# A change to a kernel

A Trainium2 kernel in Tile for eight cores. Each change is traced through the code before it is run; then its result is given, and at the end why.

## The inputs

From the reference program:

~~~python
kernel_name = 'mk_adaln_d2_jaxref_r4_4881b5'
~~~

The reference program's inputs, by name, type and shape, before any split over the cores:

~~~text
L0_attn_query: bfloat16 [4, 1024, 256]
L0_attn_Wq: bfloat16 [256, 256]
L0_attn_bq: bfloat16 [256]
L0_attn_Wk: bfloat16 [256, 256]
L0_attn_bk: bfloat16 [256]
L0_attn_Wv: bfloat16 [256, 256]
L0_attn_bv: bfloat16 [256]
L0_attn_Wo: bfloat16 [256, 256]
L0_attn_bo: bfloat16 [256]
L0_attn_conv_w: bfloat16 [16, 16, 3]
L0_attn_conv_b: bfloat16 [16]
L0_ffn_W_fc: bfloat16 [1024, 256]
L0_ffn_W_proj: bfloat16 [256, 1024]
L0_c: bfloat16 [4, 256]
L0_wmod: bfloat16 [256, 1536]
L1_attn_Wq: bfloat16 [256, 256]
L1_attn_bq: bfloat16 [256]
L1_attn_Wk: bfloat16 [256, 256]
L1_attn_bk: bfloat16 [256]
L1_attn_Wv: bfloat16 [256, 256]
L1_attn_bv: bfloat16 [256]
L1_attn_Wu: bfloat16 [256, 256]
L1_attn_bu: bfloat16 [256]
L1_attn_Wo: bfloat16 [256, 256]
L1_attn_bo: bfloat16 [256]
L1_attn_scale: bfloat16 [256]
L1_ffn_Wg: bfloat16 [256, 8]
L1_ffn_W1: bfloat16 [8, 256, 512]
L1_ffn_W2: bfloat16 [8, 256, 512]
L1_ffn_W3: bfloat16 [8, 512, 256]
L1_c: bfloat16 [4, 256]
L1_wmod: bfloat16 [256, 1536]
~~~

## The kernel

This version passes the check below. Parts that the changes do not touch are left out, as marked.

~~~python
import numpy as np
from concourse import mybir
import concourse.bass as bass
from concourse.masks import make_identity
F32 = mybir.dt.float32
F16 = mybir.dt.float16
BF = mybir.dt.bfloat16
FR = mybir.dt.float32r
A = mybir.ActivationFunctionType
O = mybir.AluOpType
AX = mybir.AxisListType.X
THETA = None
def _spike_count(y):
    mem, s = 0.0, 0
    for _ in range(5):
        r = 1.0 if mem > 1.0 else 0.0
        mem = 0.9 * mem + y - r
        s += mem > 1.0
    return s
def _thresholds():
    th = []
    for j in range(1, 6):
        lo, hi = 0.0, 4.0
        for _ in range(80):
            mid = 0.5 * (lo + hi)
            if _spike_count(mid) >= j:
                hi = mid
            else:
                lo = mid
        th.append(lo)
    return th
def input_shard_spec():
    b = ("core_a", "core_b")
    return {
        "L0_attn_query": (b, None, None),
        "L0_c": (b, None),
        "L1_c": (b, None),
        "L0_attn_Wv": ("hbm", None),
        "L0_attn_bv": ("hbm",),
        "L0_attn_conv_w": ("hbm", None, None),
    }
def kernel(tc, ins, outs):
    nc = tc.nc
    out = outs[0]
    pe, act, dve, pool, sp = nc.tensor, nc.scalar, nc.vector, nc.gpsimd, nc.sync
    pid = nc.partition_id()
    hf = pid % 2
    table = np.zeros((8, 4), np.float32)
    for r in range(8):
        table[r] = [r % 2, 1 - r % 2, -(1 - r % 2), 0]
    flag_dram = nc.inline_tensor(table, name="flag_table")
    with (
        tc.sbuf_pool(name="const", bufs=1) as cp,
        tc.sbuf_pool(name="main", bufs=1) as mp,
        tc.sbuf_pool(name="work", bufs=2) as wp,
    ):
        _body(tc, nc, ins, outs[0], pid, hf, flag_dram, cp, mp, wp)
def _body(tc, nc, ins, out, pid, hf, flag_dram, cp, mp, wp):
    pe, act, dve, pool, sp = nc.tensor, nc.scalar, nc.vector, nc.gpsimd, nc.sync
    x_in = ins["L0_attn_query"]
    orecv = cp.tile([128, 8, 512], BF, name="orecv")
    srecv = cp.tile([128, 8, 256], BF, name="srecv")
    yrecv = [cp.tile([128, 8, 512], BF, name="yrecv%d" % i) for i in range(2)]
    kcm = tc.sbuf_pool(name="attk", bufs=1)
    kp = kcm.__enter__()
    scm = tc.sbuf_pool(name="stage0", bufs=1)
    s0 = scm.__enter__()
    xt = mp.tile([128, 8, 256], BF, name="xt")
    sp.dma_start(out=xt[:, 0:4, :], in_=x_in[0, bass.ds(hf * 512, 512), :].rearrange("(j p) e -> p j e", p=128))
    sp.dma_start(out=xt[:, 4:8, :], in_=x_in[0, bass.ds(512 - hf * 512, 512), :].rearrange("(j p) e -> p j e", p=128))
    def load(name, shape, src, eng=sp, dtype=BF, pool_=cp):
        t = pool_.tile(shape, dtype, name=name)
        eng.dma_start(out=t[:], in_=src)
        return t
    def stash(dst, src, eng=sp):
        eng.dma_start(out=dst, in_=src)
        return dst
    def part(t, lo_, a):
        return lambda f: t[:].rearrange("p r f -> p (r f)")[:, lo_ : lo_ + a * f].rearrange("p (a f) -> p a f", a=a)
    c0 = load("c0", [128, 2], ins["L0_c"][0].rearrange("(a p) -> p a", p=128))
    wm0 = stash(part(orecv, 0, 2)(1536), ins["L0_wmod"][:, :].rearrange("(a p) f -> p a f", p=128))
    wq = load("wq", [128, 2, 256], ins["L0_attn_Wq"][:, :].rearrange("(a p) f -> p a f", p=128), act, pool_=s0)
    wk = load("wk", [128, 2, 256], ins["L0_attn_Wk"][:, :].rearrange("(a p) f -> p a f", p=128), act, pool_=s0)
    wv = load("wv", [128, 256], ins["L0_attn_Wv"][:, :], act, pool_=s0)
    flg = cp.tile([128, 4], F32, name="flg")
    sp.dma_start(out=flg[:], in_=flag_dram[bass.ds(pid, 1), :].broadcast_to([128, 4]))
    cw = load("cw", [16, 8, 3], ins["L0_attn_conv_w"][:, :, :].rearrange("o h t -> h o t"))
    bq0 = load("bq0", [128, 2], ins["L0_attn_bq"][:].rearrange("(a p) -> p a", p=128))
    bk0 = load("bk0", [128, 2], ins["L0_attn_bk"][:].rearrange("(a p) -> p a", p=128))
    bv0 = load("bv0", [1, 128], ins["L0_attn_bv"][:].rearrange("(a p) -> a p", a=1))
    bo0 = load("bo0", [1, 256], ins["L0_attn_bo"][:].rearrange("(a p) -> a p", a=1))
    wo = s0.tile([128, 2, 256], BF, name="wo")
    wo_src = ins["L0_attn_Wo"]
    sp.dma_start(out=wo[:, :, 0:128], in_=wo_src[:, bass.ds(hf * 128, 128)].rearrange("(a p) f -> p a f", p=128))
    sp.dma_start(out=wo[:, :, 128:256], in_=wo_src[:, bass.ds(128 - hf * 128, 128)].rearrange("(a p) f -> p a f", p=128))
    wfc = stash(part(yrecv[0], 0, 8)(256), ins["L0_ffn_W_fc"][:, :].rearrange("(a p) f -> p a f", p=128))
    wpj = stash(part(yrecv[0], 2048, 2)(1024), ins["L0_ffn_W_proj"][:, :].rearrange("(a p) f -> p a f", p=128))
    c1 = load("c1", [128, 2], ins["L1_c"][0].rearrange("(a p) -> p a", p=128))
    wm1 = stash(part(yrecv[1], 0, 2)(1536), ins["L1_wmod"][:, :].rearrange("(a p) f -> p a f", p=128))
# ... lines 100 to 105 left out
    bvu1 = cp.tile([1, 512], BF, name="bvu1")
    sp.dma_start(out=bvu1[:, 0:256], in_=ins["L1_attn_bv"][:].rearrange("(a p) -> a p", a=1))
    sp.dma_start(out=bvu1[:, 256:512], in_=ins["L1_attn_bu"][:].rearrange("(a p) -> a p", a=1))
    bo1 = load("bo1", [1, 256], ins["L1_attn_bo"][:].rearrange("(a p) -> a p", a=1))
    wg = load("wg", [128, 2, 8], ins["L1_ffn_Wg"][:, :].rearrange("(a p) f -> p a f", p=128))
    mw1 = cp.tile([128, 8, 2, 512], BF, name="mw1")
    mw2 = cp.tile([128, 8, 2, 512], BF, name="mw2")
    mw3 = cp.tile([128, 8, 4, 256], BF, name="mw3")
    for h in range(2):
        e = slice(4 * h, 4 * h + 4)
        sp.dma_start(out=mw1[:, e], in_=ins["L1_ffn_W1"][e].rearrange("x (a p) f -> p x a f", p=128))
        sp.dma_start(out=mw2[:, e], in_=ins["L1_ffn_W2"][e].rearrange("x (a p) f -> p x a f", p=128))
        sp.dma_start(out=mw3[:, e], in_=ins["L1_ffn_W3"][e].rearrange("x (a p) f -> p x a f", p=128))
    id32 = cp.tile([128, 128], F32, name="id32")
    make_identity(nc, id32[:])
    id16 = cp.tile([128, 128], F16, name="id16")
    dve.tensor_copy(id16[:], id32[:])
    idb = cp.tile([128, 128], BF, name="idb")
    dve.tensor_copy(idb[:], id32[:])
    phalf = cp.tile([128, 8], F32, name="phalf")
    pool.memset(phalf[:], -0.5)
    ones_row = cp.tile([1, 128], BF, name="ones_row")
    pool.memset(ones_row[:], 1.0)
    sel = cp.tile([16, 256], BF, name="sel")
# ... lines 130 to 132 left out
    cmask = cp.tile([128, 128], F32, name="cmask")
    pool.memset(cmask[:], 1.0)
    pool.affine_select(out=cmask[:], in_=cmask[:], pattern=[[1, 128]], compare_op=O.is_ge, fill=0.0, base=0, channel_multiplier=-1)
    bmask = cp.tile([128, 4, 32], F32, name="bmask")
# ... lines 137 to 139 left out
    def rstd_of(var_ap, n, tag):
        v = wp.tile([128, 8], F32, name="rv_" + tag, tag="rv")
        r = wp.tile([128, 8], F32, name="rr_" + tag, tag="rr", bufs=4)
        pool.tensor_scalar(v[:, :n], var_ap, 1e-5, 1.0, op0=O.add, op1=O.mult)
        pool.tensor_tensor(r[:, :n], v[:, :n], phalf[:, :n], op=O.pow)
        return r
    def stats(src, mv):
        st = wp.tile([128, 6], F32, name="bst", tag="bst", bufs=4)
        dve.bn_stats(st[:], src)
        dve.bn_aggr(mv, st[:])
    def silu_col(c, tag):
        t = cp.tile([128, 2], F32, name="sct" + tag)
        cf = cp.tile([128, 2], F32, name="scf" + tag)
        s = cp.tile([128, 2], F32, name="scs" + tag)
        act.activation(t[:], c[:], A.Tanh, scale=0.5)
        dve.tensor_scalar(cf[:], c[:], 0.5, None, op0=O.mult)
        dve.scalar_tensor_tensor(s[:], t[:], 1.0, cf[:], op0=O.add, op1=O.mult)
        s16 = cp.tile([128, 2], F16, name="sch" + tag)
        dve.tensor_copy(s16[:], s[:])
        return s, s16
    def modulation(pp, c, wm, tag):
        s, s16 = silu_col(c, tag)
        pc = pp.tile([128, 8], F32, name="pc" + tag, tag="small")
        for i, v in enumerate((0, 1, 3, 4)):
            for hh in range(2):
                for k in range(2):
                    pe.matmul(pc[:, 2 * i + hh : 2 * i + hh + 1], lhsT=wm[:, k, v * 256 + hh * 128 : v * 256 + hh * 128 + 128],
                              rhs=s16[:, k : k + 1], start=k == 0, stop=k == 1)
        cols = cp.tile([128, 8], F32, name="cols" + tag)
        dve.tensor_copy(cols[:], pc[:])
        dve.tensor_scalar(cols[:, 2:4], pc[:, 2:4], 1.0, None, op0=O.add)
        dve.tensor_scalar(cols[:, 6:8], pc[:, 6:8], 1.0, None, op0=O.add)
        wgf = s0.tile([128, 2, 512], F32, name="wgf" + tag, tag="wgf", bufs=1)
        pool.tensor_copy(wgf[:, :, 0:256], wm[:, :, 512:768])
        pool.tensor_copy(wgf[:, :, 256:512], wm[:, :, 1280:1536])
        sb = s0.tile([128, 2, 128], F32, name="scb" + tag, tag="scb")
        for k in range(2):
            dve.tensor_copy(sb[:, k, :], s[:, k : k + 1].to_broadcast([128, 128]))
        pg = pp.tile([128, 512], F32, name="pg" + tag, tag="small")
        for k in range(2):
            pe.matmul(pg[:], lhsT=sb[:, k, :], rhs=wgf[:, k, :], start=k == 0, stop=k == 1)
        g = cp.tile([128, 512], F32, name="gate" + tag)
        ab = s0.tile([128, 512], F32, name="gab" + tag, tag="gab", bufs=1)
        act.activation(ab[:], pg[:], A.Abs, scale=2.0)
        dve.tensor_scalar(g[:], pg[:], 0.0, 0.5, op0=O.is_ge, op1=O.subtract)
        dve.scalar_tensor_tensor(g[:], ab[:], 0.5, g[:], op0=O.max, op1=O.mult)
        return cols, g
    hi = s0.tile([128, 2, 1024], F16, name="hi")
    lo = s0.tile([128, 2, 1024], F16, name="lo")
    QT = kp.tile([128, 2, 1024], FR, name="QT")
    Kp = kp.tile([128, 2, 2, 514], F32, name="Kp")
    V = kp.tile([128, 8, 8, 17], F16, name="V")
    pool.memset(V[:], 1.0)
    wqT = cp.tile([128, 2, 256], BF, name="wqT")
    wkT = cp.tile([128, 2, 256], BF, name="wkT")
    wvT = cp.tile([128, 2, 128], BF, name="wvT")
    wt = cp.tile([128, 2, 24], F32, name="wt")
    wfcT = cp.tile([128, 2, 1024], BF, name="wfcT")
    wpjT = cp.tile([128, 8, 256], BF, name="wpjT")
    woTg = cp.tile([128, 2, 256], F16, name="woTg")
    l1T = {n: cp.tile([128, 2, 256], BF, name="l1T" + n) for n in ("Wq", "Wk")}
    l1vuT = cp.tile([128, 2, 512], BF, name="l1vuT")
    l1oT = cp.tile([128, 2, 256], F16, name="l1oT")
    xb = mp.tile([128, 4, 256], F32, name="xb")
    with tc.psum_pool(name="ps0", bufs=2) as pp:
        def transw(dsts, blocks, copy):
            ps = pp.tile([128, 8, 128], BF, name="trw", tag="trw")
            for i, b in enumerate(blocks):
                pe.transpose(ps[:, i, :], b, idb[:])
            for d, sl in dsts:
                copy(d, ps[:, sl, :])
        def vcopy(d, s):
            dve.tensor_copy(d, s)
        def acopy(d, s):
            act.activation(d, s, A.Copy)
        transw([(wkT[:].rearrange("p k (a f) -> p (k a) f", a=2), slice(0, 4)), (wqT[:].rearrange("p k (a f) -> p (k a) f", a=2), slice(4, 8))],
               [wk[:, a, k * 128 : k * 128 + 128] for k in range(2) for a in range(2)]
               + [wq[:, a, k * 128 : k * 128 + 128] for k in range(2) for a in range(2)], acopy)
        transw([(wvT[:], slice(0, 2))], [wv[:, k * 128 : k * 128 + 128] for k in range(2)], acopy)
        cols0, gate0 = modulation(pp, c0, wm0, "0")
        pw = pp.tile([128, 2, 24], F32, name="pw", tag="small")
# ... lines 221 to 223 left out
        sa16 = cp.tile([128, 2], F16, name="sa16")
        dve.tensor_copy(sa16[:], cols0[:, 0:2])
        pb = pp.tile([128, 4], F32, name="pb", tag="small")
        for i, w in enumerate((wqT, wkT)):
            for m in range(2):
                for k in range(2):
                    pe.matmul(pb[:, 2 * i + m : 2 * i + m + 1], lhsT=w[:, k, m * 128 : m * 128 + 128], rhs=sa16[:, k : k + 1], start=k == 0, stop=k == 1)
        bqk = cp.tile([128, 4], F32, name="bqk")
        dve.tensor_tensor(bqk[:, 0:2], pb[:, 0:2], bq0[:], op=O.add)
        dve.tensor_scalar(bqk[:, 0:2], bqk[:, 0:2], 0.25, None, op0=O.mult)
        dve.tensor_tensor(bqk[:, 2:4], pb[:, 2:4], bk0[:], op=O.add)
        padc = cp.tile([128, 2, 2], F32, name="padc")
        dve.tensor_scalar(padc[:, 0, :], bqk[:, 2:4], flg[:, 2:3], None, op0=O.mult)
        dve.tensor_scalar(padc[:, 1, :], bqk[:, 2:4], flg[:, 0:1], -1.0, op0=O.mult, op1=O.mult)
        mv = cp.tile([128, 8, 2], F32, name="mv0")
        for j in range(8):
            stats(xt[:, j, :], mv[:, j, :])
        for n in range(2):
            xn = s0.tile([128, 4, 256], F32, name="xn", tag="xn", bufs=2)
            r = rstd_of(mv[:, 4 * n : 4 * n + 4, 1], 4, "n%d" % n)
            for j in range(4):
                jj = 4 * n + j
                dve.tensor_scalar(xn[:, j, :], xt[:, jj, :], mv[:, jj, 0:1], r[:, j : j + 1], op0=O.subtract, op1=O.mult)
            for k in range(2):
                pt = pp.tile([128, 512], F32, name="ptx", tag="ptx")
                for j in range(4):
                    pe.transpose(pt[:, j * 128 : j * 128 + 128], xn[:, j, k * 128 : k * 128 + 128], id32[:])
                s = slice(n * 512, n * 512 + 512)
                act.activation(hi[:, k, s], pt[:], A.Copy, scale=cols0[:, 2 + k : 3 + k])
                dve.scalar_tensor_tensor(lo[:, k, s], pt[:], cols0[:, 2 + k : 3 + k], hi[:, k, s], op0=O.mult, op1=O.subtract)
        def project(w, m, n):
            ps = pp.tile([128, 512], F32, name="prj", tag="prj")
            i = 0
            for src in (hi, lo):
                for k in range(2):
                    pe.matmul(ps[:], lhsT=w[:, k, m * 128 : m * 128 + 128], rhs=src[:, k, n * 512 : n * 512 + 512], start=i == 0, stop=i == 3)
                    i += 1
            return ps
        for m in range(2):
            for n in range(2):
                ps = project(wkT, m, n)
                act.activation(Kp[:, m, n, 1:513], ps[:], A.Copy)
            for n, col, src, f, c in ((0, 0, (1, 512), 0, 0), (1, 513, (0, 1), 0, 0), (0, 513, (1, 1), 1, 1), (1, 0, (0, 512), 1, 1)):
                dve.tensor_scalar(Kp[:, m, n, col : col + 1], Kp[:, m, src[0], src[1] : src[1] + 1], flg[:, f : f + 1], padc[:, c, m : m + 1], op0=O.mult, op1=O.add)
        for n in (1, 0):
            for m in range(2):
                ps = project(wqT, m, n)
                act.activation(QT[:, m, n * 512 : n * 512 + 512], ps[:], A.Identity, scale=0.25, bias=bqk[:, m : m + 1])
        sab = cp.tile([128, 2, 128], F16, name="sab")
        for k in range(2):
            dve.tensor_copy(sab[:, k, :], cols0[:, k : k + 1].to_broadcast([128, 128]))
        for j in range(8):
            ps = pp.tile([128, 128], F32, name="prv", tag="prj")
            for k in range(2):
                pe.matmul(ps[:], lhsT=hi[:, k, j * 128 : j * 128 + 128], rhs=wvT[:, k, :], start=k == 0, stop=False)
            for k in range(2):
                pe.matmul(ps[:], lhsT=sab[:, k, :], rhs=wvT[:, k, :], start=False, stop=False)
            pe.matmul(ps[:], lhsT=ones_row[:], rhs=bv0[:], start=False, stop=True)
            act.activation(V[:, j, :, 0:16], ps[:].rearrange("p (o d) -> p o d", o=8), A.Copy)
        Kc = {}
        def conv(o, m, eng):
            if m == 0:
                Kc[o] = kp.tile([128, 2, 1024], FR, name="kc", tag="kc", bufs=3)
            taps = [Kp[:, m, :, t : t + 512] for t in range(3)]
            w = [wt[:, m, 3 * o + t : 3 * o + t + 1] for t in range(3)]
            dst = Kc[o][:, m, :].rearrange("p (s f) -> p s f", s=2)
            if eng is dve:
                a = kp.tile([128, 2, 512], F32, name="cva", tag="cva", bufs=1)
                dve.tensor_scalar(a[:], taps[0], w[0], None, op0=O.mult)
                dve.scalar_tensor_tensor(a[:], taps[1], w[1], a[:], op0=O.mult, op1=O.add)
                dve.scalar_tensor_tensor(dst, taps[2], w[2], a[:], op0=O.mult, op1=O.add)
            else:
                a = kp.tile([128, 2, 512], F32, name="cpa", tag="cpa", bufs=1)
                b = kp.tile([128, 2, 512], F32, name="cpb", tag="cpb", bufs=1)
                pool.tensor_scalar(a[:], taps[0], w[0], 0.0, op0=O.mult, op1=O.add)
                pool.tensor_scalar(b[:], taps[1], w[1], 0.0, op0=O.mult, op1=O.add)
                pool.tensor_tensor(a[:], a[:], b[:], op=O.add)
                pool.tensor_scalar(b[:], taps[2], w[2], 0.0, op0=O.mult, op1=O.add)
                pool.tensor_tensor(dst, a[:], b[:], op=O.add)
        for o in range(2):
            for m in range(2):
                conv(o, m, dve)
        pbo = pp.tile([128, 256], F32, name="pbo", tag="small")
        pe.matmul(pbo[:], lhsT=ones_row[:], rhs=bo0[:], start=True, stop=True)
        tg = s0.tile([128, 256], F32, name="tg0", tag="tg")
# ... lines 309 to 311 left out
        pso = pp.tile([128, 8, 128], BF, name="trw", tag="trw")
# ... lines 313 to 325 left out
        cols1, gate1 = modulation(pp, c1, wm1, "1")
        pso = pp.tile([128, 8, 128], BF, name="trw3", tag="trw")
# ... lines 328 to 330 left out
        sc1f = cp.tile([128, 2], F32, name="sc1f")
# ... lines 332 to 337 left out
    for o in range(2, 8):
        for m in range(2):
            conv(o, m, pool)
    Oo = mp.tile([128, 4, 8, 16], F16, name="Oo")
    Own = mp.tile([128, 4, 8, 16], F16, name="Own")
    ORDER = [4, 5, 6, 7, 0, 1, 2, 3]
    units = [(o, q) for o in range(8) for q in ORDER]
    with (
        tc.psum_pool(name="psS", bufs=2) as pS,
        tc.psum_pool(name="psT", bufs=2) as pT,
        tc.psum_pool(name="psO", bufs=2) as pO,
        tc.sbuf_pool(name="att", bufs=3) as ap,
    ):
        P, PT, OP = {}, {}, {}
        def scores(i):
            o, q = units[i]
            S = pS.tile([128, 1024], F32, name="S", tag="S")
            for m in range(2):
                for n in range(2):
                    pe.matmul(S[:, n * 512 : n * 512 + 512], lhsT=QT[:, m, q * 128 : q * 128 + 128], rhs=Kc[o][:, m, n * 512 : n * 512 + 512], start=m == 0, stop=m == 1)
            nm = ap.tile([128, 1], F32, name="nm", tag="nm", bufs=4)
            dve.tensor_reduce(nm[:], S[:], axis=AX, op=O.max, negate=True)
            P[i] = ap.tile([128, 1024], F16, name="P", tag="P")
            act.activation(P[i][:], S[:], A.Exp, bias=nm[:])
        def transp(i):
            ps = pT.tile([128, 1024], F16, name="pt", tag="pt")
            for kb in range(8):
                pe.transpose(ps[:, kb * 128 : kb * 128 + 128], P[i][:, kb * 128 : kb * 128 + 128], id16[:])
            PT[i] = ap.tile([128, 1024], F16, name="PT", tag="PT")
            if i % 2:
                dve.tensor_copy(PT[i][:], ps[:])
            else:
                act.activation(PT[i][:], ps[:], A.Copy)
            del P[i]
        def av(i):
            o, q = units[i]
            if q == 4:
                OP[o] = pO.tile([128, 8, 17], F32, name="op", tag="op")
            for kb in range(8):
                pe.matmul(OP[o][:, q, :], lhsT=PT[i][:, kb * 128 : kb * 128 + 128], rhs=V[:, kb, o, :], start=kb == 0, stop=kb == 7)
            del PT[i]
            if q in (7, 3):
                g = 4 if q == 7 else 0
                rc = ap.tile([128, 4], F32, name="rc", tag="rc")
                dve.reciprocal(rc[:], OP[o][:, g : g + 4, 16])
                dst = Oo if q == 7 else Own
                dve.tensor_tensor(dst[:, :, o, :], OP[o][:, g : g + 4, 0:16], rc[:].unsqueeze(2).to_broadcast([128, 4, 16]), op=O.mult)
# ... lines 385 to 397 left out
    mp = lcm.__enter__()
    fcm = tc.sbuf_pool(name="ffn", bufs=2, reuse_waits="tile")
    wp = fcm.__enter__()
    x1 = mp.tile([128, 4, 256], F32, name="x1")
    x2 = mp.tile([128, 4, 256], F32, name="x2")
    x3 = mp.tile([128, 4, 256], F32, name="x3")
    theta = _thresholds()
    def norm_T(pp, x, cols, ci, dst, tag):
        for j in range(4):
            m_ = wp.tile([128, 2], F32, name="mv" + tag, tag="mvn", bufs=4)
            stats(x[:, j, :], m_[:])
            r = rstd_of(m_[:, 1:2], 1, tag + str(j))
            xn_ = wp.tile([128, 256], F16, name="xn" + tag, tag="xnn", bufs=4)
            dve.tensor_scalar(xn_[:], x[:, j, :], m_[:, 0:1], r[:, 0:1], op0=O.subtract, op1=O.mult)
            pt = pp.tile([128, 2, 128], F16, name="ptn" + tag, tag="ptn")
            for k in range(2):
                pe.transpose(pt[:, k, :], xn_[:, k * 128 : k * 128 + 128], id16[:])
            for k in range(2):
                act.activation(dst[:, k, j * 128 : j * 128 + 128], pt[:, k, :], A.Identity, scale=cols[:, ci + 2 + k : ci + 3 + k], bias=cols[:, ci + k : ci + k + 1])
    with tc.psum_pool(name="ps2", bufs=2) as pp:
        orot = mp.tile([128, 512], F16, name="orot")
        peer = orecv[:].rearrange("p (b h) f -> p b h f", h=2)
        dve.tensor_copy(orot[:].bitcast(BF), peer[:, bass.ds(pid // 2, 1), bass.ds(1 - hf, 1), :].rearrange("p a b f -> p (a b f)"))
        OT = mp.tile([128, 2, 512], F16, name="OT")
        for j in range(4):
            pt = pp.tile([128, 2, 128], F16, name="pto", tag="ptn")
            pe.transpose(pt[:, 0, :], Own[:, j].rearrange("p o d -> p (o d)"), id16[:])
            pe.transpose(pt[:, 1, :], orot[:, j * 128 : j * 128 + 128], id16[:])
            act.activation(OT[:, :, j * 128 : j * 128 + 128], pt[:], A.Copy)
            px = pp.tile([128, 256], F32, name="px", tag="px")
# ... lines 428 to 430 left out
        h2 = mp.tile([128, 2, 512], F16, name="h2")
        norm_T(pp, x1, cols0, 4, h2, "a")
        hid = wp.tile([128, 8, 512], BF, name="hid", bufs=1)
        for f in range(8):
            ph = pp.tile([128, 512], F32, name="ph", tag="ph")
            for k in range(2):
                pe.matmul(ph[:], lhsT=wfcT[:, k, f * 128 : f * 128 + 128], rhs=h2[:, k, :], start=k == 0, stop=k == 1)
            rl = wp.tile([128, 512], F16, name="rl", tag="rl", bufs=3)
            act.activation(rl[:], ph[:], A.Relu)
            dve.tensor_tensor(hid[:, f, :], rl[:], rl[:], op=O.mult)
        gb5 = cp.tile([128, 256], F32, name="gb5")
        dve.tensor_scalar(gb5[:], gate0[:, 256:512], 0.2, None, op0=O.mult)
        for j in range(4):
            py = pp.tile([128, 256], F32, name="py", tag="px")
            for f in range(8):
                pe.matmul(py[:], lhsT=hid[:, f, j * 128 : j * 128 + 128], rhs=wpjT[:, f, :], start=f == 0, stop=f == 7)
            cnt = wp.tile([128, 256], BF, name="cnt", tag="cnt")
# ... lines 448 to 450 left out
            sg = wp.tile([128, 256], F32, name="sg", tag="sg")
            dve.tensor_tensor(sg[:], cnt[:], gb5[:], op=O.mult)
            dve.tensor_tensor(x2[:, j, :], sg[:], x1[:, j, :], op=O.add)
        pbo = pp.tile([128, 256], F32, name="pbo1", tag="px")
        pe.matmul(pbo[:], lhsT=ones_row[:], rhs=bo1[:], start=True, stop=True)
        tg = wp.tile([128, 256], F32, name="tg1", tag="tg", bufs=1)
        dve.tensor_tensor(tg[:], pbo[:], gate1[:, 0:256], op=O.mult)
        x2b = mp.tile([128, 4, 256], F32, name="x2b")
        for j in range(4):
            dve.tensor_tensor(x2b[:, j, :], x2[:, j, :], tg[:], op=O.add)
        bqf = cp.tile([128, 4], F32, name="bqf")
        bqm = cp.tile([128, 4], F32, name="bqm")
# ... lines 463 to 465 left out
        h3 = mp.tile([128, 2, 512], F16, name="h3")
# ... lines 467 to 470 left out
    q1 = wp.tile([128, 2, 512], F16, name="q1", bufs=1)
    k1 = wp.tile([128, 2, 512], F16, name="k1", bufs=1)
    kn = wp.tile([128, 4, 256], F16, name="kn", bufs=1)
    vu = wp.tile([128, 4, 512], F16, name="vu", bufs=1)
    St = wp.tile([128, 4, 2, 128], BF, name="St", bufs=1)
    with (
        tc.psum_pool(name="psA", bufs=1) as pE,
        tc.psum_pool(name="psB", bufs=2) as pp,
        tc.psum_pool(name="psC", bufs=1) as pS,
    ):
        for i, (w, dst) in enumerate(((l1T["Wk"], k1), (l1T["Wq"], q1))):
            bi = 2 if i == 0 else 0
            for m in range(2):
                ps = pp.tile([128, 512], F32, name="pqk", tag="b")
                for k in range(2):
                    pe.matmul(ps[:], lhsT=w[:, k, m * 128 : m * 128 + 128], rhs=h3[:, k, :], start=k == 0, stop=k == 1)
                e = wp.tile([128, 512], F32, name="eluE", tag="eluE")
                a = wp.tile([128, 512], F32, name="eluA", tag="eluA")
# ... lines 489 to 491 left out
        for j in range(4):
            ps = pp.tile([128, 512], F32, name="pvu", tag="b")
# ... lines 494 to 497 left out
        for j in range(4):
            pt = pp.tile([128, 2, 128], F16, name="ptk", tag="b")
# ... lines 500 to 502 left out
        Sps = [pS.tile([128, 128], F32, name="S%d" % m) for m in range(2)]
# ... lines 504 to 510 left out
        Rm = wp.tile([128, 2, 128], BF, name="Rm", bufs=1)
        first = srecv[:].rearrange("p (b h) f -> p b h f", h=2)[:, :, 0, :]
        dve.tensor_scalar(Rm[:].rearrange("p m f -> p (m f)"), first[:, bass.ds(pid // 2, 1), :].rearrange("p a f -> p (a f)"), flg[:, 0:1], None, op0=O.mult)
        z = wp.tile([128, 4, 256], F16, name="z", bufs=1)
        ET = {}
        for cpair in range(2):
            eps = [pE.tile([128, 4, 128], F32, name="e%d" % hl, tag="e%d" % hl) for hl in range(4)]
# ... lines 518 to 523 left out
            for hl in range(4):
                t = wp.tile([128, 4, 128], BF, name="et", tag="et", bufs=8)
                dve.tensor_tensor(t[:], eps[hl][:], cmask[:].unsqueeze(1).to_broadcast([128, 4, 128]), op=O.mult)
                ET[cpair, hl] = t
        for j in range(4):
            po = pp.tile([128, 256], F32, name="po", tag="b")
# ... lines 530 to 541 left out
            sq = wp.tile([128, 256], BF, name="sq", tag="sq")
            ss = wp.tile([128, 2], F32, name="ss", tag="ss", bufs=4)
            act.activation(sq[:], po[:], A.Square, accum_out=ss[:, 0:1])
            rm = wp.tile([128, 2], F32, name="rm", tag="rm", bufs=4)
            pool.tensor_scalar(ss[:, 1:2], ss[:, 0:1], 1.0 / 256.0, 0.0, op0=O.mult, op1=O.add)
            half = wp.tile([128, 1], F32, name="half", tag="half", bufs=4)
# ... lines 548 to 552 left out
        zT = wp.tile([128, 2, 512], F16, name="zT", bufs=1)
        for j in range(4):
            pt = pp.tile([128, 2, 128], F16, name="ptz", tag="b")
# ... lines 556 to 558 left out
            px = pp.tile([128, 256], F32, name="px3", tag="b")
# ... lines 560 to 565 left out
    h4 = mp.tile([128, 2, 512], F16, name="h4")
    acc = mp.tile([128, 4, 256], F32, name="acc")
    with (
        tc.psum_pool(name="psH", bufs=2) as pH,
        tc.psum_pool(name="psY", bufs=2) as pY,
        tc.psum_pool(name="psG", bufs=1) as pG,
    ):
        norm_T(pG, x3, cols1, 4, h4, "c")
        comb = mp.tile([128, 4, 8], F32, name="comb")
        pl = pG.tile([128, 4, 8], F32, name="pl", tag="ptn")
# ... lines 576 to 578 left out
        lg = mp.tile([128, 4, 8], F32, name="lg")
        dve.tensor_copy(lg[:], pl[:])
        top = mp.tile([128, 4, 8], F32, name="top")
        for j in range(4):
            dve.max(top[:, j, :], lg[:, j, :])
        wd = mp.tile([128, 4, 2], F32, name="wd")
# ... lines 585 to 588 left out
        cm = mp.tile([128, 2, 4, 8], F32, name="cm")
# ... lines 590 to 593 left out
        for e in range(8):
            g = wp.tile([128, 4, 512], F16, name="moeg", tag="moeg")
            for f in range(4):
                pa = pH.tile([128, 512], F32, name="pa", tag="pa")
                pb = pH.tile([128, 512], F32, name="pbm", tag="pb")
# ... lines 599 to 602 left out
                s = wp.tile([128, 512], F16, name="sil", tag="sil", bufs=3)
                act.activation(s[:], pa[:], A.Silu)
                dve.tensor_tensor(g[:, f, :], pb[:], s[:], op=O.mult)
            for j in range(4):
                py = pY.tile([128, 256], F32, name="pym", tag="py")
# ... lines 608 to 613 left out
        ys = mp.tile([128, 4, 256], BF, name="ys")
        for g2 in range(2):
            for j in (2 * g2, 2 * g2 + 1):
                t = wp.tile([128, 256], F32, name="fin", tag="fin")
# ... lines 618 to 630 left out
~~~

## The check

Each version is built for the chip and then run in the instruction-level simulator with its race detector on. The run must end, and the outputs must be finite and agree with the reference within bounds. A version can fail by a data race, a semaphore race, a deadlock, NaN or inf, wrong values, a read of memory that it has not written, or a refusal by the build. The simulator fills memory that was never written with NaN and refuses most reads of bytes that still belong to an earlier tile. Tile gives a tile its slot at its first write; tiles of one tag take their slots in the order in which the code first writes them, while other ready work may be reordered; a deadlock over slots is found when the kernel is built.

## Change 1, to the kernel above

~~~diff
--- before.py
+++ after.py
@@ -35,8 +35,6 @@
         "L0_attn_query": (b, None, None),
         "L0_c": (b, None),
         "L1_c": (b, None),
-        "L0_attn_Wv": ("hbm", None),
-        "L0_attn_bv": ("hbm",),
         "L0_attn_conv_w": ("hbm", None, None),
     }
 def kernel(tc, ins, outs):
@@ -77,17 +75,22 @@
         return dst
     def part(t, lo_, a):
         return lambda f: t[:].rearrange("p r f -> p (r f)")[:, lo_ : lo_ + a * f].rearrange("p (a f) -> p a f", a=a)
-    c0 = load("c0", [128, 2], ins["L0_c"][0].rearrange("(a p) -> p a", p=128))
-    wm0 = stash(part(orecv, 0, 2)(1536), ins["L0_wmod"][:, :].rearrange("(a p) f -> p a f", p=128))
+    c0 = load("c0", [128, 2], ins["L0_c"][0].rearrange("(a p) -> p a", p=128), act)
+    wm0a = stash(part(orecv, 0, 2)(512), ins["L0_wmod"][:, 0:512].rearrange("(a p) f -> p a f", p=128), act)
+    wk = load("wk", [128, 2, 256], ins["L0_attn_Wk"][:, :].rearrange("(a p) f -> p a f", p=128), act, pool_=s0)
     wq = load("wq", [128, 2, 256], ins["L0_attn_Wq"][:, :].rearrange("(a p) f -> p a f", p=128), act, pool_=s0)
-    wk = load("wk", [128, 2, 256], ins["L0_attn_Wk"][:, :].rearrange("(a p) f -> p a f", p=128), act, pool_=s0)
-    wv = load("wv", [128, 256], ins["L0_attn_Wv"][:, :], act, pool_=s0)
+    wv = s0.tile([128, 2, 256], BF, name="wv")
+    bv0 = cp.tile([128, 2], BF, name="bv0")
+    for i in range(2):
+        rows = bass.ds(hf * 128 if i == 0 else 128 - hf * 128, 128)
+        sp.dma_start(out=wv[:, i, :], in_=ins["L0_attn_Wv"][rows, :])
+        sp.dma_start(out=bv0[:, i : i + 1], in_=ins["L0_attn_bv"][rows].rearrange("(p a) -> p a", a=1))
     flg = cp.tile([128, 4], F32, name="flg")
     sp.dma_start(out=flg[:], in_=flag_dram[bass.ds(pid, 1), :].broadcast_to([128, 4]))
     cw = load("cw", [16, 8, 3], ins["L0_attn_conv_w"][:, :, :].rearrange("o h t -> h o t"))
     bq0 = load("bq0", [128, 2], ins["L0_attn_bq"][:].rearrange("(a p) -> p a", p=128))
     bk0 = load("bk0", [128, 2], ins["L0_attn_bk"][:].rearrange("(a p) -> p a", p=128))
-    bv0 = load("bv0", [1, 128], ins["L0_attn_bv"][:].rearrange("(a p) -> a p", a=1))
+    wm0b = stash(part(orecv, 1024, 2)(1024), ins["L0_wmod"][:, 512:1536].rearrange("(a p) f -> p a f", p=128))
     bo0 = load("bo0", [1, 256], ins["L0_attn_bo"][:].rearrange("(a p) -> a p", a=1))
     wo = s0.tile([128, 2, 256], BF, name="wo")
     wo_src = ins["L0_attn_Wo"]
@@ -124,6 +127,8 @@
     dve.tensor_copy(idb[:], id32[:])
     phalf = cp.tile([128, 8], F32, name="phalf")
     pool.memset(phalf[:], -0.5)
+    ones32 = cp.tile([128, 128], F32, name="ones32")
+    pool.memset(ones32[:], 1.0)
     ones_row = cp.tile([1, 128], BF, name="ones_row")
     pool.memset(ones_row[:], 1.0)
     sel = cp.tile([16, 256], BF, name="sel")
@@ -154,24 +159,26 @@
         act.activation(t[:], c[:], A.Tanh, scale=0.5)
         dve.tensor_scalar(cf[:], c[:], 0.5, None, op0=O.mult)
         dve.scalar_tensor_tensor(s[:], t[:], 1.0, cf[:], op0=O.add, op1=O.mult)
+        return s
+    def columns(pp, s, wsl, vs, tag):
         s16 = cp.tile([128, 2], F16, name="sch" + tag)
         dve.tensor_copy(s16[:], s[:])
-        return s, s16
-    def modulation(pp, c, wm, tag):
-        s, s16 = silu_col(c, tag)
-        pc = pp.tile([128, 8], F32, name="pc" + tag, tag="small")
-        for i, v in enumerate((0, 1, 3, 4)):
+        n = 2 * len(vs)
+        pc = pp.tile([128, n], F32, name="pc" + tag, tag="small")
+        for i, v in enumerate(vs):
             for hh in range(2):
                 for k in range(2):
-                    pe.matmul(pc[:, 2 * i + hh : 2 * i + hh + 1], lhsT=wm[:, k, v * 256 + hh * 128 : v * 256 + hh * 128 + 128],
+                    pe.matmul(pc[:, 2 * i + hh : 2 * i + hh + 1], lhsT=wsl(v)[:, k, hh * 128 : hh * 128 + 128],
                               rhs=s16[:, k : k + 1], start=k == 0, stop=k == 1)
-        cols = cp.tile([128, 8], F32, name="cols" + tag)
+        cols = cp.tile([128, n], F32, name="cols" + tag)
         dve.tensor_copy(cols[:], pc[:])
-        dve.tensor_scalar(cols[:, 2:4], pc[:, 2:4], 1.0, None, op0=O.add)
-        dve.tensor_scalar(cols[:, 6:8], pc[:, 6:8], 1.0, None, op0=O.add)
+        for i in range(1, len(vs), 2):
+            dve.tensor_scalar(cols[:, 2 * i : 2 * i + 2], pc[:, 2 * i : 2 * i + 2], 1.0, None, op0=O.add)
+        return cols
+    def gates(pp, s, wsl, tag):
         wgf = s0.tile([128, 2, 512], F32, name="wgf" + tag, tag="wgf", bufs=1)
-        pool.tensor_copy(wgf[:, :, 0:256], wm[:, :, 512:768])
-        pool.tensor_copy(wgf[:, :, 256:512], wm[:, :, 1280:1536])
+        pool.tensor_copy(wgf[:, :, 0:256], wsl(2))
+        pool.tensor_copy(wgf[:, :, 256:512], wsl(5))
         sb = s0.tile([128, 2, 128], F32, name="scb" + tag, tag="scb")
         for k in range(2):
             dve.tensor_copy(sb[:, k, :], s[:, k : k + 1].to_broadcast([128, 128]))
@@ -183,16 +190,13 @@
         act.activation(ab[:], pg[:], A.Abs, scale=2.0)
         dve.tensor_scalar(g[:], pg[:], 0.0, 0.5, op0=O.is_ge, op1=O.subtract)
         dve.scalar_tensor_tensor(g[:], ab[:], 0.5, g[:], op0=O.max, op1=O.mult)
-        return cols, g
-    hi = s0.tile([128, 2, 1024], F16, name="hi")
-    lo = s0.tile([128, 2, 1024], F16, name="lo")
+        return g
     QT = kp.tile([128, 2, 1024], FR, name="QT")
     Kp = kp.tile([128, 2, 2, 514], F32, name="Kp")
     V = kp.tile([128, 8, 8, 17], F16, name="V")
     pool.memset(V[:], 1.0)
-    wqT = cp.tile([128, 2, 256], BF, name="wqT")
-    wkT = cp.tile([128, 2, 256], BF, name="wkT")
-    wvT = cp.tile([128, 2, 128], BF, name="wvT")
+    xT = s0.tile([128, 2, 1024], BF, name="xT")
+    rbc = s0.tile([128, 1024], F32, name="rbc")
     wt = cp.tile([128, 2, 24], F32, name="wt")
     wfcT = cp.tile([128, 2, 1024], BF, name="wfcT")
     wpjT = cp.tile([128, 8, 256], BF, name="wpjT")
@@ -212,84 +216,121 @@
             dve.tensor_copy(d, s)
         def acopy(d, s):
             act.activation(d, s, A.Copy)
-        transw([(wkT[:].rearrange("p k (a f) -> p (k a) f", a=2), slice(0, 4)), (wqT[:].rearrange("p k (a f) -> p (k a) f", a=2), slice(4, 8))],
-               [wk[:, a, k * 128 : k * 128 + 128] for k in range(2) for a in range(2)]
-               + [wq[:, a, k * 128 : k * 128 + 128] for k in range(2) for a in range(2)], acopy)
-        transw([(wvT[:], slice(0, 2))], [wv[:, k * 128 : k * 128 + 128] for k in range(2)], acopy)
-        cols0, gate0 = modulation(pp, c0, wm0, "0")
+        for n in range(2):
+            ps = pp.tile([128, 2, 4, 128], BF, name="trx", tag="trw")
+            for k in range(2):
+                for jj in range(4):
+                    pe.transpose(ps[:, k, jj, :], xt[:, 4 * n + jj, k * 128 : k * 128 + 128], idb[:])
+            acopy(xT[:, :, n * 512 : n * 512 + 512], ps[:].rearrange("p k j f -> p k (j f)"))
+        s_0 = silu_col(c0, "0")
+        sbh = s0.tile([128, 2, 128], F16, name="sbh")
+        for k in range(2):
+            dve.tensor_copy(sbh[:, k, :], s_0[:, k : k + 1].to_broadcast([128, 128]))
+        prow = pp.tile([128, 512], F32, name="prow", tag="prow", bufs=1)
+        for k in range(2):
+            pe.matmul(prow[:], lhsT=sbh[:, k, :], rhs=wm0a[:, k, :], start=k == 0, stop=k == 1)
+        rs = cp.tile([128, 2, 3, 2], F32, name="rs")
+        nmean = cp.tile([128, 3, 2], F32, name="nmean")
+        def shift(i, w, a):
+            junk = s0.tile([128, 256], BF, name="wjunk", tag="wjunk", bufs=2)
+            dve.scalar_tensor_tensor(junk[:], prow[:, 0:256], 1.0, w[:, a, :], op0=O.mult, op1=O.mult, accum_out=rs[:, 1, i, a : a + 1])
+        def centred(i, w, a, lo=True):
+            wf = s0.tile([128, 256], F32, name="wf", tag="wf", bufs=2)
+            dve.scalar_tensor_tensor(wf[:], prow[:, 256:512], 1.0, w[:, a, :], op0=O.add, op1=O.mult, accum_out=rs[:, 0, i, a : a + 1])
+            dve.tensor_scalar(nmean[:, i, a : a + 1], rs[:, 0, i, a : a + 1], -1.0 / 256.0, None, op0=O.mult)
+            h = s0.tile([128, 256], F16, name="wh", tag="wh", bufs=2)
+            act.activation(h[:], wf[:], A.Identity, bias=nmean[:, i, a : a + 1])
+            l = None
+            if lo:
+                l = s0.tile([128, 256], F16, name="wl", tag="wl", bufs=2)
+                dve.scalar_tensor_tensor(l[:], wf[:], nmean[:, i, a : a + 1], h[:], op0=O.add, op1=O.subtract)
+            return h, l
+        def weightT(i, w, copy):
+            t = s0.tile([128, 2, 2, 256], F16, name="wT%d" % i)
+            ps = pp.tile([128, 2, 2, 2, 128], F16, name="trq", tag="trw")
+            for a in range(2):
+                for z_, part_ in enumerate(centred(i, w, a)):
+                    for k in range(2):
+                        pe.transpose(ps[:, z_, k, a, :], part_[:, k * 128 : k * 128 + 128], id16[:])
+            copy(t[:].rearrange("p z k (a f) -> p (z k a) f", a=2), ps[:].rearrange("p z k a f -> p (z k a) f"))
+            return t
+        wkT = weightT(1, wk, acopy)
+        mv = cp.tile([128, 8, 2], F32, name="mv0")
+        r = cp.tile([128, 8], F32, name="r0")
+        dg = s0.tile([128, 8, 128], F32, name="dg")
+        for n in range(2):
+            js = slice(4 * n, 4 * n + 4)
+            for j in range(4 * n, 4 * n + 4):
+                stats(xt[:, j, :], mv[:, j, :])
+            pool.tensor_scalar(r[:, js], mv[:, js, 1], 1e-5, 1.0, op0=O.add, op1=O.mult)
+            pool.tensor_tensor(r[:, js], r[:, js], phalf[:, js], op=O.pow)
+            for j in range(4 * n, 4 * n + 4):
+                pool.tensor_scalar(dg[:, j, :], id32[:], r[:, j : j + 1], 0.0, op0=O.mult, op1=O.add)
+            pr = pp.tile([128, 512], F32, name="pr", tag="prj")
+            pe.matmul(pr[:], lhsT=ones32[:], rhs=dg[:, js, :].rearrange("p j f -> p (j f)"), start=True, stop=True)
+            acopy(rbc[:, n * 512 : n * 512 + 512], pr[:])
+        def project(w, m, n):
+            ps = pp.tile([128, 512], F32, name="prj", tag="prj")
+            i = 0
+            for z_ in range(2):
+                for k in range(2):
+                    pe.matmul(ps[:], lhsT=w[:, z_, k, m * 128 : m * 128 + 128], rhs=xT[:, k, n * 512 : n * 512 + 512], start=i == 0, stop=i == 3)
+                    i += 1
+            return ps
+        for a in range(2):
+            shift(1, wk, a)
+        bk = cp.tile([128, 2], F32, name="bk")
+        dve.tensor_tensor(bk[:], rs[:, 1, 1, :], bk0[:], op=O.add)
+        padc = cp.tile([128, 2, 2], F32, name="padc")
+        dve.tensor_scalar(padc[:, 0, :], bk[:], flg[:, 2:3], None, op0=O.mult)
+        dve.tensor_scalar(padc[:, 1, :], bk[:], flg[:, 0:1], -1.0, op0=O.mult, op1=O.mult)
         pw = pp.tile([128, 2, 24], F32, name="pw", tag="small")
         for m in range(2):
             pe.matmul(pw[:, m, :], lhsT=sel[:, m * 128 : m * 128 + 128], rhs=cw[:].rearrange("h o t -> h (o t)"), start=True, stop=True)
         dve.tensor_copy(wt[:], pw[:])
-        sa16 = cp.tile([128, 2], F16, name="sa16")
-        dve.tensor_copy(sa16[:], cols0[:, 0:2])
-        pb = pp.tile([128, 4], F32, name="pb", tag="small")
-        for i, w in enumerate((wqT, wkT)):
-            for m in range(2):
-                for k in range(2):
-                    pe.matmul(pb[:, 2 * i + m : 2 * i + m + 1], lhsT=w[:, k, m * 128 : m * 128 + 128], rhs=sa16[:, k : k + 1], start=k == 0, stop=k == 1)
-        bqk = cp.tile([128, 4], F32, name="bqk")
-        dve.tensor_tensor(bqk[:, 0:2], pb[:, 0:2], bq0[:], op=O.add)
-        dve.tensor_scalar(bqk[:, 0:2], bqk[:, 0:2], 0.25, None, op0=O.mult)
-        dve.tensor_tensor(bqk[:, 2:4], pb[:, 2:4], bk0[:], op=O.add)
-        padc = cp.tile([128, 2, 2], F32, name="padc")
-        dve.tensor_scalar(padc[:, 0, :], bqk[:, 2:4], flg[:, 2:3], None, op0=O.mult)
-        dve.tensor_scalar(padc[:, 1, :], bqk[:, 2:4], flg[:, 0:1], -1.0, op0=O.mult, op1=O.mult)
-        mv = cp.tile([128, 8, 2], F32, name="mv0")
-        for j in range(8):
-            stats(xt[:, j, :], mv[:, j, :])
-        for n in range(2):
-            xn = s0.tile([128, 4, 256], F32, name="xn", tag="xn", bufs=2)
-            r = rstd_of(mv[:, 4 * n : 4 * n + 4, 1], 4, "n%d" % n)
-            for j in range(4):
-                jj = 4 * n + j
-                dve.tensor_scalar(xn[:, j, :], xt[:, jj, :], mv[:, jj, 0:1], r[:, j : j + 1], op0=O.subtract, op1=O.mult)
-            for k in range(2):
-                pt = pp.tile([128, 512], F32, name="ptx", tag="ptx")
-                for j in range(4):
-                    pe.transpose(pt[:, j * 128 : j * 128 + 128], xn[:, j, k * 128 : k * 128 + 128], id32[:])
-                s = slice(n * 512, n * 512 + 512)
-                act.activation(hi[:, k, s], pt[:], A.Copy, scale=cols0[:, 2 + k : 3 + k])
-                dve.scalar_tensor_tensor(lo[:, k, s], pt[:], cols0[:, 2 + k : 3 + k], hi[:, k, s], op0=O.mult, op1=O.subtract)
-        def project(w, m, n):
-            ps = pp.tile([128, 512], F32, name="prj", tag="prj")
-            i = 0
-            for src in (hi, lo):
-                for k in range(2):
-                    pe.matmul(ps[:], lhsT=w[:, k, m * 128 : m * 128 + 128], rhs=src[:, k, n * 512 : n * 512 + 512], start=i == 0, stop=i == 3)
-                    i += 1
-            return ps
         for m in range(2):
             for n in range(2):
                 ps = project(wkT, m, n)
-                act.activation(Kp[:, m, n, 1:513], ps[:], A.Copy)
+                dve.tensor_tensor(Kp[:, m, n, 1:513], ps[:], rbc[:, n * 512 : n * 512 + 512], op=O.mult)
             for n, col, src, f, c in ((0, 0, (1, 512), 0, 0), (1, 513, (0, 1), 0, 0), (0, 513, (1, 1), 1, 1), (1, 0, (0, 512), 1, 1)):
-                dve.tensor_scalar(Kp[:, m, n, col : col + 1], Kp[:, m, src[0], src[1] : src[1] + 1], flg[:, f : f + 1], padc[:, c, m : m + 1], op0=O.mult, op1=O.add)
+                act.activation(Kp[:, m, n, col : col + 1], Kp[:, m, src[0], src[1] : src[1] + 1], A.Identity, scale=flg[:, f : f + 1], bias=padc[:, c, m : m + 1])
+        wqT = weightT(0, wq, acopy)
+        for a in range(2):
+            shift(0, wq, a)
+        bq = cp.tile([128, 2], F32, name="bq")
+        dve.tensor_tensor(bq[:], rs[:, 1, 0, :], bq0[:], op=O.add)
+        dve.tensor_scalar(bq[:], bq[:], 0.25, None, op0=O.mult)
         for n in (1, 0):
             for m in range(2):
                 ps = project(wqT, m, n)
-                act.activation(QT[:, m, n * 512 : n * 512 + 512], ps[:], A.Identity, scale=0.25, bias=bqk[:, m : m + 1])
-        sab = cp.tile([128, 2, 128], F16, name="sab")
-        for k in range(2):
-            dve.tensor_copy(sab[:, k, :], cols0[:, k : k + 1].to_broadcast([128, 128]))
+                qf = s0.tile([128, 512], F32, name="qf", tag="qf", bufs=2)
+                dve.tensor_tensor(qf[:], ps[:], rbc[:, n * 512 : n * 512 + 512], op=O.mult)
+                act.activation(QT[:, m, n * 512 : n * 512 + 512], qf[:], A.Identity, scale=0.25, bias=bq[:, m : m + 1])
+        wvT = s0.tile([128, 2, 128], F16, name="wvT")
+        psv = pp.tile([128, 2, 128], F16, name="trv", tag="trw")
+        vh, _ = centred(2, wv, 0, lo=False)
+        for k in range(2):
+            pe.transpose(psv[:, k, :], vh[:, k * 128 : k * 128 + 128], id16[:])
+        acopy(wvT[:], psv[:])
         for j in range(8):
             ps = pp.tile([128, 128], F32, name="prv", tag="prj")
             for k in range(2):
-                pe.matmul(ps[:], lhsT=hi[:, k, j * 128 : j * 128 + 128], rhs=wvT[:, k, :], start=k == 0, stop=False)
-            for k in range(2):
-                pe.matmul(ps[:], lhsT=sab[:, k, :], rhs=wvT[:, k, :], start=False, stop=False)
-            pe.matmul(ps[:], lhsT=ones_row[:], rhs=bv0[:], start=False, stop=True)
-            act.activation(V[:, j, :, 0:16], ps[:].rearrange("p (o d) -> p o d", o=8), A.Copy)
+                pe.matmul(ps[:], lhsT=xT[:, k, j * 128 : j * 128 + 128], rhs=wvT[:, k, :], start=k == 0, stop=k == 1)
+            act.activation(V[:, j, :, 0:16], ps[:].rearrange("p (o d) -> p o d", o=8), A.Copy, scale=r[:, j : j + 1])
         Kc = {}
         def conv(o, m, eng):
             if m == 0:
-                Kc[o] = kp.tile([128, 2, 1024], FR, name="kc", tag="kc", bufs=3)
+                Kc[o] = kp.tile([128, 2, 1024], FR, name="kc", tag="kc", bufs=4)
             taps = [Kp[:, m, :, t : t + 512] for t in range(3)]
             w = [wt[:, m, 3 * o + t : 3 * o + t + 1] for t in range(3)]
             dst = Kc[o][:, m, :].rearrange("p (s f) -> p s f", s=2)
             if eng is dve:
-                a = kp.tile([128, 2, 512], F32, name="cva", tag="cva", bufs=1)
-                dve.tensor_scalar(a[:], taps[0], w[0], None, op0=O.mult)
+                a = kp.tile([128, 2, 512], F32, name="cva", tag="cva", bufs=2)
+                if o == 0:
+                    act.activation(a[:], taps[1], A.Copy, scale=w[1])
+                    taps[1], w[1] = taps[0], w[0]
+                else:
+                    dve.tensor_scalar(a[:], taps[0], w[0], None, op0=O.mult)
                 dve.scalar_tensor_tensor(a[:], taps[1], w[1], a[:], op0=O.mult, op1=O.add)
                 dve.scalar_tensor_tensor(dst, taps[2], w[2], a[:], op0=O.mult, op1=O.add)
             else:
@@ -300,9 +341,15 @@
                 pool.tensor_tensor(a[:], a[:], b[:], op=O.add)
                 pool.tensor_scalar(b[:], taps[2], w[2], 0.0, op0=O.mult, op1=O.add)
                 pool.tensor_tensor(dst, a[:], b[:], op=O.add)
-        for o in range(2):
-            for m in range(2):
-                conv(o, m, dve)
+        for m in range(2):
+            conv(0, m, dve)
+        for a in range(2):
+            shift(2, wv, a)
+        cv = cp.tile([128, 2], F32, name="cv")
+        dve.tensor_tensor(cv[:], rs[:, 1, 2, :], bv0[:], op=O.add)
+        w0 = lambda v: wm0a[:, :, v * 256 : v * 256 + 256] if v < 2 else wm0b[:, :, v * 256 - 512 : v * 256 - 256]
+        cols0 = columns(pp, s_0, w0, (3, 4), "0")
+        gate0 = gates(pp, s_0, w0, "0")
         pbo = pp.tile([128, 256], F32, name="pbo", tag="small")
         pe.matmul(pbo[:], lhsT=ones_row[:], rhs=bo0[:], start=True, stop=True)
         tg = s0.tile([128, 256], F32, name="tg0", tag="tg")
@@ -323,7 +370,10 @@
                [l1w[n][:, a, k * 128 : k * 128 + 128] for n in ("Wq", "Wk") for k in range(2) for a in range(2)], acopy)
         transw([(l1vuT[:].rearrange("p k (i a f) -> p (k i a) f", i=2, a=2), slice(0, 8))],
                [l1w[n][:, a, k * 128 : k * 128 + 128] for k in range(2) for n in ("Wv", "Wu") for a in range(2)], acopy)
-        cols1, gate1 = modulation(pp, c1, wm1, "1")
+        s_1 = silu_col(c1, "1")
+        w1 = lambda v: wm1[:, :, v * 256 : v * 256 + 256]
+        cols1 = columns(pp, s_1, w1, (0, 1, 3, 4), "1")
+        gate1 = gates(pp, s_1, w1, "1")
         pso = pp.tile([128, 8, 128], BF, name="trw3", tag="trw")
         for k in range(2):
             for a in range(2):
@@ -335,20 +385,21 @@
     scm.__exit__(None, None, None)
     cc_cm = tc.collective(replica_groups=[list(range(8))], shared_outs=[orecv[:], srecv[:], yrecv[0][:], yrecv[1][:]], sems=4)
     cc = cc_cm.__enter__()
-    for o in range(2, 8):
+    for o in range(1, 8):
         for m in range(2):
-            conv(o, m, pool)
+            conv(o, m, dve if o == 4 else pool)
     Oo = mp.tile([128, 4, 8, 16], F16, name="Oo")
     Own = mp.tile([128, 4, 8, 16], F16, name="Own")
     ORDER = [4, 5, 6, 7, 0, 1, 2, 3]
     units = [(o, q) for o in range(8) for q in ORDER]
     with (
-        tc.psum_pool(name="psS", bufs=2) as pS,
-        tc.psum_pool(name="psT", bufs=2) as pT,
-        tc.psum_pool(name="psO", bufs=2) as pO,
+        tc.psum_pool(name="psS", bufs=3) as pS,
+        tc.psum_pool(name="psT", bufs=1) as pT,
+        tc.psum_pool(name="psO", bufs=1) as pO,
         tc.sbuf_pool(name="att", bufs=3) as ap,
     ):
         P, PT, OP = {}, {}, {}
+        Obank = pO.tile([128, 2, 8, 17], F32, name="Obank")
         def scores(i):
             o, q = units[i]
             S = pS.tile([128, 1024], F32, name="S", tag="S")
@@ -372,7 +423,7 @@
         def av(i):
             o, q = units[i]
             if q == 4:
-                OP[o] = pO.tile([128, 8, 17], F32, name="op", tag="op")
+                OP[o] = Obank[:, o % 2]
             for kb in range(8):
                 pe.matmul(OP[o][:, q, :], lhsT=PT[i][:, kb * 128 : kb * 128 + 128], rhs=V[:, kb, o, :], start=kb == 0, stop=kb == 7)
             del PT[i]
@@ -423,13 +474,14 @@
             pt = pp.tile([128, 2, 128], F16, name="pto", tag="ptn")
             pe.transpose(pt[:, 0, :], Own[:, j].rearrange("p o d -> p (o d)"), id16[:])
             pe.transpose(pt[:, 1, :], orot[:, j * 128 : j * 128 + 128], id16[:])
-            act.activation(OT[:, :, j * 128 : j * 128 + 128], pt[:], A.Copy)
+            for k in range(2):
+                act.activation(OT[:, k, j * 128 : j * 128 + 128], pt[:, k, :], A.Identity, bias=cv[:, k : k + 1])
             px = pp.tile([128, 256], F32, name="px", tag="px")
             for k in range(2):
                 pe.matmul(px[:], lhsT=OT[:, k, j * 128 : j * 128 + 128], rhs=woTg[:, k, :], start=k == 0, stop=k == 1)
             dve.tensor_tensor(x1[:, j, :], px[:], xb[:, j, :], op=O.add)
         h2 = mp.tile([128, 2, 512], F16, name="h2")
-        norm_T(pp, x1, cols0, 4, h2, "a")
+        norm_T(pp, x1, cols0, 0, h2, "a")
         hid = wp.tile([128, 8, 512], BF, name="hid", bufs=1)
         for f in range(8):
             ph = pp.tile([128, 512], F32, name="ph", tag="ph")
~~~

### Trace

1. Hunks in order.
 - Spec: `L0_attn_Wv` and `L0_attn_bv` lose their "hbm" split.
 - Loads: `wm0` becomes `wm0a` and `wm0b` in `orecv`; `wv` is [128,2,256]; `bv0` is [128,2].
 - `ones32` is new in `cp`.
 - `modulation` splits into `columns` and `gates`; `hi`, `lo` and the old `wqT`/`wkT`/`wvT` go; `xT` and `rbc` arrive.
 - Stage 0 folds the layer norm into the weights: `prow`, `rs`, `nmean`, `wf`, `wh`, `wl`, `wT0/1`, `dg`, `qf`. Tag "ptx" goes and "prow" (bufs=1) comes.
 - `kc` bufs 3 to 4, `cva` 1 to 2; the first tap for o=0 moves to ScalarE.
 - `cv`, `cols0` and `gate0` are made later; `cols1`/`gate1` use the new helpers.
 - Convolutions 1..7 follow stage 0, with o=4 on VectorE.
 - Attention PSUM becomes 3/1/1 with a single `Obank`.
 - `OT` is made by two biased activations; `norm_T` takes ci=0.

2. Wv rows. For hf=1, i=0 reads rows 128..255 and i=1 reads 0..127. This is the arrangement of `wo` (`hf * 128`, then `128 - hf * 128`). `centred(2, wv, 0, lo=False)` uses own rows only, giving 128 columns = 8 heads x 16. `bv0[:, i : i + 1]` receives [128,1] from a [128] slice. Both columns are written before `cv` reads them.

3. Stash offsets. `part(orecv, 0, 2)(512)` covers elements 0..1023 and `part(orecv, 1024, 2)(1024)` covers 1024..3071, out of 4096. No overlap. `w0(1)` is `wm0a[256:512]`, `w0(2)` is `wm0b[0:256]`, `w0(5)` is `wm0b[768:1024]`, and `w0(3)`, `w0(4)` are 256..767. Every index stays inside and `orecv` is not shared until the collective opens after stage 0.

4. Is the algebra the same? `prow` = sum over k of `sbh[:, k, :]`.T @ `wm0a[:, k, :]`: columns 0..255 are shift, 256..511 scale, repeated on all partitions. `wf` = (scale+1)*w with its row sum in `rs[:, 0, i, a]`; `nmean` is minus that over 256. Since sum((x-mean)*w) = sum(x*(w-mean(w))), projecting raw `xT` and multiplying by rstd gives the old result. `wh + wl` carries the centred weight in two F16 parts. For the 4-matmul group, i runs 0..3 with start at 0 and stop at 3. It closes.

5. Who writes rstd? `r[:, js]` is written for n=0,1 by the two GpSimd instructions, from SBUF only. `dg[:, j, :]` = identity * r. A ones matrix times the diagonals puts r of token f in column f on every partition, so `rbc` matches the token order of `xT` (block `4 * n + jj`). K uses `rbc`; V has tokens on partitions and uses `scale=r[:, j : j + 1]`. Both axes are right.

6. Bias terms. `shift` sums `prow[:, 0:256]*w` per output row into `rs[:, 1, i, a]`. `bk` and `bq` add the loaded biases and `bq` is scaled by 0.25, as before. `Kp` still excludes the bias at interior columns and the edges use the same `flg` and `padc` numbers, now in an `Identity` with pointer scale and bias: ScalarE computes func(scale*in+bias). Old V included shift and bv; now `V` omits them. `V[..., 16]` remains 1.0, so normalised attention weights sum to one and adding `cv` afterwards is equal. `OT[:, 0]` is Own with `cv[:, 0]`, `OT[:, 1]` is the peer with `cv[:, 1]`.

7. Legality. `prow`, `pr` and `psv` are read only by VectorE or ScalarE; each VectorE instruction has one PSUM tensor. GpSimd reads only SBUF. The Trainium skill forbids GpSimd any PSUM access and allows VectorE one PSUM tensor input. The transposes are BF to BF and F16 to F16. The `accum_out` targets are F32.

8. PSUM in `ps0`: trw 2 (the [2,2,2,128] F16 tile is 2048 B), small 2, prow 1, prj 2 = 7 banks among printed tags. Attention: S 3x2, pt 1, Obank 2*8*17*4 = 1088 B in 1 bank = 8. It fits exactly.

9. `Obank`. For o=0, q=4 writes half 0; at o=1 half 1; at o=2 half 0 again. Can a `start` damage another head's sums? The Trainium skill says the first matmul of a group clears the bits of the bank, not its data. Each unit's eight matmuls are issued together and finish before the next unit's start, so a completed sum is never added to again. Matmuls against VectorE reads of the other half are same-bank accesses within one tile, which Tile orders. The o=2 overwrite waits for the o=0 reads of the same tile.

10. Slots of `kc`. Kc[0] is written in stage 0 and Kc[1..3] take the other three slots on GpSimd. Kc[4] on VectorE needs Kc[0] released after the eight o=0 units, each needing a VectorE `tensor_reduce`. Does the VectorE convolution, earlier in the code, block them? Its first two instructions need only `cva`; the last waits for the slot, and other ready VectorE work may pass it. Kc[5] on GpSimd follows Kc[4]; no printed attention instruction needs GpSimd. No cycle appears. `pt` with one slot only serialises transposes and copies; P and PT keep three each. The driver loop is left out.

11. Convolution o=0: ScalarE writes taps[1]*w[1], then index 1 is replaced by tap 0 and the last instruction adds tap 2. All three taps are counted once.

12. Modulation columns. `columns` with (3,4) makes [shift, scale+1] in 0:2 and 2:4; `norm_T` with ci=0 reads `2 + k` and `k`. `cols1` with four entries adds one at i=1 and 3, and its ci=4 use survives.

13. Space per partition.
 - `attk`: 8192+8224+2176+4*8192+2*4096+4096+4096 = 67744, up 12288.
 - `stage0` printed: 12288 for weights, wgf, scb, gab and tg, plus 26624 new = 38912, up 10752.
 - `main`: 10240; `work`: 320.
 - `const`: receives 28672, expert weights 49152, the rest about 26500: near 104400, down 2816.
 - Total near 221600.
 Physical space is 229376. The Trainium skill gives about 212992 usable after the SWDGE descriptor scratch, which this sum would exceed by about 8.6 KB. The printed DMAs run on `sp` and `act` only, so they need no such rings; whether the build reserves them is not printed, and lines 100 to 105 are left out. This stays open as the one real risk.

14. Weighing. Arithmetic, bank use, slot order and names all close. A refusal for space is the only candidate fault and rests on a reservation that no printed line decides. The riskiest new access is the shared `Obank`, closed by Tile's ordering of accesses to one bank in one tile and by whole groups per unit. The forecast is a pass, with build space as the reservation.

Verdict before the run: it passes the check (chance of passing: 62 in 100).

### Result

The version was refused by the build.

~~~text
ValueError: Not enough space for pool "stage0" with 38 kb per partition, max_allocated=0 in MemoryType.SB. There was 30 kb per partition left
Pool allocated at kernel.py:83
~~~

## Trying a fix

Step 13 found this limit: its 38912 bytes are the message's 38 kb for "stage0", and its 12288-byte growth of `attk` helped leave 30 kb. The repair must free at least 8 kb. `rbc`, `dg` and `qf` are finished before their convolution scratch counterparts `cpa`, `cpb` and `cva` are first written.

~~~diff
--- before.py
+++ after.py
@@ -197,5 +197,5 @@
     pool.memset(V[:], 1.0)
     xT = s0.tile([128, 2, 1024], BF, name="xT")
-    rbc = s0.tile([128, 1024], F32, name="rbc")
+    rbc = kp.tile([128, 1024], F32, name="rbc", tag="cpa", bufs=1)
     wt = cp.tile([128, 2, 24], F32, name="wt")
     wfcT = cp.tile([128, 2, 1024], BF, name="wfcT")
@@ -258,5 +258,5 @@
         mv = cp.tile([128, 8, 2], F32, name="mv0")
         r = cp.tile([128, 8], F32, name="r0")
-        dg = s0.tile([128, 8, 128], F32, name="dg")
+        dg = kp.tile([128, 8, 128], F32, name="dg", tag="cpb", bufs=1)
         for n in range(2):
             js = slice(4 * n, 4 * n + 4)
@@ -304,5 +304,5 @@
             for m in range(2):
                 ps = project(wqT, m, n)
-                qf = s0.tile([128, 512], F32, name="qf", tag="qf", bufs=2)
+                qf = kp.tile([128, 512], F32, name="qf", tag="cva", bufs=2)
                 dve.tensor_tensor(qf[:], ps[:], rbc[:, n * 512 : n * 512 + 512], op=O.mult)
                 act.activation(QT[:, m, n * 512 : n * 512 + 512], qf[:], A.Identity, scale=0.25, bias=bq[:, m : m + 1])
~~~

`stage0` drops by 4096 + 4096 + 4096 bytes to 26 kb against 30 kb left. `attk` does not grow: each moved tile is no larger than its tag's slot and keeps its slot count. All accesses to the moved tiles precede the convolutions that reuse them, so no slot cycle appears. The attention pool needs about 12.5 kb where `stage0` was. The remaining risk is a later fault that the refusal hid, in left-out lines, the shared `Obank` or the numbers. Chance of passing: 77 in 100.

The patched version passed the check.

The run confirms that the space shortage is gone and that no later fault stops the check; the patched version was not run on a chip. The patch cures the fault, but no run tested its three moves separately. It gives up an overlap: the first `cpa` write now waits for the last read of `rbc` in the Q projections, and `cva` waits for `qf`. Sharing slots inside `s0` was another place, but `dg` with `wgf` frees only 4096 bytes, so more than that one share would be needed; no run tested it.

## Why change 1 failed

The rule that decides the case is the capacity of SBUF: pools open together must fit in the roughly 208 KiB per partition that the Trainium skill (SBUF) calls usable on trn2. Before the change two things kept these lines inside it: `stage0` held 28160 bytes, with `hi`, `lo` and two `xn`, and `attk` had three `kc` slots and one `cva`.

On a chip. The build refuses this version, so no program exists and nothing reaches a chip.

The trace in hindsight. Step 13 went wrong. Its sum is close enough, and it noted the excess of about 8.6 KB. The 320 for `work` is the figure from before the change: stage 0 no longer calls `rstd_of`, so only `bst` is left there, and the sum is about 200 bytes too high. The fall of 2816 given for `const` is 2624 by the printed tiles, each padded to 32 bytes. Neither slip matters beside the excess. The step then set the limit aside, as an open risk only, with "The printed DMAs run on `sp` and `act` only, so they need no such rings". That assumed, without any support, that the 16 KiB scratch may be reserved only when a kernel issues DMAs from GpSimd.

The SBUF page takes the scratch off the 224 KiB with no such condition, and the space that the build reported as left fits that figure. Taking the page's number at its word gave the refusal before the run.

Step 14 repeats the error by resting on "a reservation that no printed line decides". The banks of step 8 and the `kc` slots of step 10 hold up, and the patched version, which keeps those lines, passed. Step 1 says that the first tap for o=0 moves to ScalarE; the code gives ScalarE the middle one, `taps[1]`, as step 11 has it. The trace named no second fault.

To carry over. When a change adds tiles or `bufs` to pools that are open together, add all of them up against the roughly 208 KiB per partition that the Trainium skill calls usable on trn2, even if no printed DMA is issued from GpSimd.
